# A change to a kernel

A Trainium2 kernel in raw Bass. Each change is traced through the code before it is run; then its result is given, and at the end why.

## The inputs

The reference program's inputs, by name, type and shape:

~~~text
L0_attn_x: float32 [2, 1024, 128]
L0_attn_time_mix_k: float32 [1, 1, 128]
L0_attn_time_mix_v: float32 [1, 1, 128]
L0_attn_time_mix_r: float32 [1, 1, 128]
L0_attn_time_decay: float32 [128]
L0_attn_time_first: float32 [128]
L0_attn_Wk: float32 [128, 128]
L0_attn_Wv: float32 [128, 128]
L0_attn_Wr: float32 [128, 128]
L0_attn_Wo: float32 [128, 128]
L0_ffn_Ws: float32 [128, 8]
L0_ffn_bs: float32 [8]
L0_ffn_Wg: float32 [8, 128, 344]
L0_ffn_Wu: float32 [8, 128, 344]
L0_ffn_Wd: float32 [8, 344, 128]
L1_attn_Wq: float32 [128, 128]
L1_attn_Wk: float32 [128, 128]
L1_attn_Wv: float32 [128, 128]
L1_attn_Wg: float32 [128, 128]
L1_attn_Wo: float32 [128, 128]
L1_attn_gn_w: float32 [128]
L1_attn_gn_b: float32 [128]
L1_ffn_rw1: float32 [128, 128]
L1_ffn_rb1: float32 [128]
L1_ffn_rw2: float32 [128, 8]
L1_ffn_rb2: float32 [8]
L1_ffn_we1: float32 [8, 128, 512]
L1_ffn_be1: float32 [8, 512]
L1_ffn_we2: float32 [8, 512, 128]
L1_ffn_be2: float32 [8, 128]
~~~

## The kernel

This version passes the check below. Parts that the changes do not touch are left out, as marked.

~~~python
from contextlib import ExitStack
import numpy as np
import concourse.bass as bass
from concourse import mybir
F32 = mybir.dt.float32
F32R = mybir.dt.float32r
BF16 = mybir.dt.bfloat16
I32 = mybir.dt.int32
ALU = mybir.AluOpType
ACT = mybir.ActivationFunctionType
AX = mybir.AxisListType
P = 128
NB, S = 2, 1024
T = NB * S
NT = S // P
HALF = 512
NH = S // HALF
HT = HALF // P
E, K = 8, 2
# ... lines 20 to 24 left out
KIND = {0: 0, 2: 0, 3: 1, 5: 1}
CALL = {0: 0, 2: 1, 3: 0, 5: 1}
SUB = {0: 0, 2: 1, 3: 2, 5: 3}
GRP = 4
NSB = GRP * -(-(K * S // P + E - 1) // GRP)
NS = NB * NSB
# ... lines 31 to 36 stand in the diff
          {"centre": 0, "square": 1, "root": 1, "scale": 2, "tr0": 3, "tr1": 4, "copy0": 4, "copy1": 5, "z0": 7, "z1": 8,
           "silu0": 8, "silu1": 9, "logits": 11, "pick": 12, "count": 12, "slots": 13, "tanh": 14, "weights": 15}]
HR = 4
# ... lines 40 to 47 stand in the diff
BS = WS + 2 * E
NCOL = BS + 2 * E
K_ID, K_BLOCK, K_GQ, K_GK = (P * i for i in range(4))
# ... lines 51 to 61 left out
M_MIX, M_O, M_QK, M_VG, M_RO, M_R1 = 0, 3 * P, 4 * P, 8 * P, 10 * P, 11 * P
NSQ = 12 * P
NBIAS = F1 + P
class Steps:
    def __init__(self, sem, names):
        self.sem, self.names = sem, list(names)
    def done(self, rnd, name):
        return rnd * len(self.names) + (self.names.index(name) + 1)
# ... lines 70 to 73 left out
def norm_round(f, b):
    return f * NB + b
def norm_slot(f, b):
    return b if f in KIND else 1
def build_block(nc, x_in, w0_in, w1_in, cols_in, sq_in, gn_in, const_in, bconst_in, bias_in, rope_in, decay_in, out):
    ctx = ExitStack()
    with ctx:
        def sb(name, shape, dt=F32):
            return ctx.enter_context(nc.sbuf_tensor(name, shape, dt))
        def sem(name):
            return ctx.enter_context(nc.semaphore(name))
# ... lines 85 to 89 left out
        sq = sb("sq", [P, NSQ])
# ... lines 91 to 98 left out
        xnT = sb("xnT", [P, 1 + S])
        zT = sb("zT", [P, S])
        lg = sb("lg", [P, NT * E])
        beats = sb("beats", [P, 2, NT * E * E])
        rank = sb("rank", [P, NT * E])
        pick = sb("pick", [P, K, NT * E])
# ... lines 105 to 108 left out
        count = sb("count", [P, 5, E * NT])
# ... lines 110 to 126 left out
        yg = sb("yg", [P, K, NT, P])
# ... lines 128 to 143 left out
        rw_pp, rw_aa, rw_bb = (carve(1 + S) for _ in range(3))
        rw_ex = carve(NH, 4, HALF)
# ... lines 146 to 163 left out
        bank = [ctx.enter_context(nc.psum_tensor(f"bank{i}", [P, HALF], F32)) for i in range(8)]
        up = bank[0:4]
        hT = bank[4:6]
        xT = bank[6]
        ybank = bank[7]
        ntr = bank[5:7]
        rbank = bank[4]
        zbank = bank[0:2]
# ... lines 172 to 190 left out
        SET_DVE = Steps(sem("set_dve"), ["bconst", "p1", "r1", "b1", "p2", "r2", "b2", "p3", "b3"])
        NM_DVE = Steps(sem("nm_dve"), ["sum"] + [f"{s}{i}" for s in ("cen", "var") for i in range(NH)]
                       + ["eps", "bits", "guess"] + NEWTON + [f"xn{i}" for i in range(NH)])
        NM_PE = Steps(sem("nm_pe"), [f"tr{i}" for i in range(NH)])
        NM_ACT = Steps(sem("nm_act"), [f"{s}{i}" for s in ("sq", "xnT") for i in range(NH)])
        ROUTE = ["lg", "gt", "eq", "tie", "beat", "rank", "sel", "pick0", "pick1", "picked", "two", "gap",
                 "cnt", "pre", "sum", "tile127", "tiles_i", "tiles", "end", "start", "before", "base", "slot", "mine",
                 "pos", "idx", "ended", "owner", "te", "w0", "w1"]
        RT_PE = [Steps(sem("rt0_pe"), ["logits", "count"]), Steps(sem("rt1_pe"), ["z0", "z1", "logits", "count"])]
        RT_ACT = [Steps(sem("rt0_act"), ["tanh"]), Steps(sem("rt1_act"), ["z0", "z1", "tanh"])]
        RT_DVE = [Steps(sem("rt0_dve"), ROUTE), Steps(sem("rt1_dve"), ["res"] + ROUTE)]
        ADDS = ["a0"] + [s for t in range(1, NT) for s in (f"a{t}", f"b{t - 1}")] + [f"b{NT - 1}"]
        ADD_DVE = Steps(sem("add_dve"), ADDS)
# ... lines 204 to 220 left out
        RW_SET = Steps(sem("rw_set"), [f"omm{i}" for i in range(3)] + [f"w{i}" for i in range(6)]
                       + ["neg", "pp0", "aa0", "bb0"])
        RW_EXP = Steps(sem("rw_exp"), ["exp"])
        RW_EXPS = Steps(sem("rw_exps"), [f"exp{i}" for i in range(NH)])
# ... lines 225 to 230 stand in the diff
                          ("kv", "aa", "bb", "n1", "n2", "num")]
                       + [f"{s}{i}" for i in range(NH) for s in ("rec", "wkv", "rwkv")] + [f"x{i}" for i in range(NH)])
        RE_PE = Steps(sem("re_pe"), ["proj0", "tr0", "proj1"]
                      + [s for c in range(NCH) for s in
                         [s for q in range(4) for s in [f"sc{c}_{q}"] + ([f"out{c - 1}_{q}"] if c else [])]
                         + [f"cross{c}", f"kv{c}"]
                         + ([f"tr{c + 1}"] if c + 1 < NCH else []) + ([f"proj{c + 2}"] if c + 2 < NCH else [])]
                      + [f"out{NCH - 1}_{q}" for q in range(4)])
        RO_PE = Steps(sem("ro_pe"), [s for i in range(NH) for s in (f"oT{i}", f"o{i}")])
        KT = [f"kT{{0}}_{q}" for q in range(4)] + ["qgT{0}"]
        RE_ACT = Steps(sem("re_act"), ["v0", "gate0"] + [s.format(0) for s in KT] + ["v1", "gate1"]
                       + [s for c in range(NCH) for s in
                          ([f"oc0"] if c == HT else [])
                          + ([s.format(c + 1) for s in KT] if c + 1 < NCH else [])
                          + ([f"v{c + 2}", f"gate{c + 2}"] if c + 2 < NCH else [])
                          + ([f"sq0"] if c == HT else [])])
        RO_ACT = Steps(sem("ro_act"), ["oc1", "sq1"] + [f"oT{i}" for i in range(NH)])
        GN = [["sum", "cen"], ["var", "eps", "bits", "guess"] + NEWTON, ["norm", "gw"], ["gb", "og"]]
        ROPE = ["t1_", "t2_", "qk", "qg", "kg"]
        RE_DVE = Steps(sem("re_dve"), [f"{s}0" for s in ROPE] + ["qm0"]
                       + [s for c in range(NCH) for s in
                          ([f"{n}{c + 1}" for n in ROPE] if c + 1 < NCH else [])
                          + [f"A{c}_{q}" for q in range(4)] + [f"kvm{c}", f"S{c}"]
                          + ([f"qm{c + 1}"] if c + 1 < NCH else [])
                          + ([n + "_0" for n in GN[c - HT]] if c >= HT else [])])
        RO_DVE = Steps(sem("ro_dve"), [n + "_1" for part in GN for n in part] + [f"x{i}" for i in range(NH)])
# ... lines 257 to 265 left out
            own = stage[k][:, e, :]
            return own[:, 0:WD[k]], heads(own[:, WD[k]:], CH[k], P)
# ... lines 268 to 273 stand in the diff
            first()
            for r in range(NRP):
# ... lines 276 to 281 left out
        def _(sp):
# ... lines 283 to 285 left out
            for dst, src in ((const, const_in), (colv, cols_in), (bconst_raw, bconst_in), (bias_raw, bias_in),
                             (sq, sq_in)):
                sp.dma_start(dst[:, :], src).then_inc(ld_small, 16)
# ... lines 289 to 323 left out
        def _(pe):
            mm = nc.tensor.matmul
            owners = [pe.alloc_register(f"owner{i}") for i in range(BODY)]
            ident = const[:, K_ID:K_ID + P]
            def after(steps, rnd, name):
                pe.wait_ge(steps.sem, steps.done(rnd, name))
            def norm(f, b):
                for i in range(NH):
                    norm_half(f, b, i, ntr[i])
            def norm_half(f, b, i, to):
                after(NM_DVE, norm_round(f, b), f"xn{i}")
                for t in range(HT):
                    last = nc.tensor.transpose(to[:, t * P:(t + 1) * P], xn[:, norm_slot(f, b), i * HT + t, :], ident)
                last.then_inc(NM_PE.sem, 1)
            def route(f, b):
# ... lines 339 to 353 stand in the diff
                if k == 0:
                    after(NM_ACT, norm_round(f, b), f"xnT{NH - 1}")
                src = (xnT[:, 1:1 + S], zT)[k]
                for t in range(NT):
                    if k == 1 and t % HT == 0:
                        after(RT_ACT[1], CALL[f] * NB + b, f"z{t // HT}")
                    last = mm(to[:, t * E:(t + 1) * E], src[:, t * P:(t + 1) * P],
                              colv[:, WS + k * E:WS + (k + 1) * E], start=True, stop=True)
                last.then_inc(RT_PE[k].sem, 1)
            def route_count(f, b, to):
                k = KIND[f]
                after(RT_DVE[k], CALL[f] * NB + b, "sel")
                mm(to[:, 64:128], bconst[:, B_TRI:B_TRI + P], sel[:], start=True, stop=True)
                mm(to[:, 128:192], bconst[:, B_ONE:B_ONE + P], sel[:], start=True, stop=True).then_inc(RT_PE[k].sem, 1)
            def beside(f, j):
                k, b = KIND[f], 1
                v, n, at = CALL[f] * NB + b, norm_round(f, b), BESIDE[k]
                if j in [at.get(s) for s in ("tr0", "tr1", "z0", "z1", "logits", "count")]:
                    pe.wait_ge(EX[k].xlo_ready, CALL[f] * NG + (j + 1) // GRP + 1)
                if j == at["tr0"]:
                    norm_half(f, b, 0, xT)
                if j == at["tr1"]:
                    after(NM_ACT, n, "xnT0")
                    norm_half(f, b, 1, xT)
                for i in range(NH):
# ... lines 379 to 385 stand in the diff
                    route_count(f, b, xT)
            def beside_left(f, j):
                k, b = KIND[f], 1
                v, at = CALL[f] * NB + b, BESIDE[k]
                if at["tr1"] < j <= at["tr1"] + GRP:
                    after(NM_ACT, norm_round(f, b), f"xnT{NH - 1}")
                if "z1" in at and at["z1"] < j <= at["z1"] + GRP:
                    after(RT_ACT[1], v, "z1")
                if at["count"] < j <= at["count"] + GRP:
                    after(RT_DVE[k], v, "pre")
            def experts(f):
                k = KIND[f]
                ex, ch = EX[k], CH[k]
                v0, vq = CALL[f] * NS, CALL[f] * NG
# ... lines 400 to 433 left out
                def project_down(j, i, e, pair):
                    if i % 2 == 0:
                        pe.wait_ge(ex.y_copied, CALL[f] * NS // 2 + (pair + 1))
# ... lines 437 to 503 left out
            def project(b, c):
# ... lines 505 to 511 left out
                mm(bank[1][:, 0:2 * P], xt, sq[:, M_VG:M_VG + 2 * P], start=True, stop=True).then_inc(RE_PE.sem, 1)
            def transpose(b, c):
                after(RE_DVE, b, f"kg{c}")
                for j, src in enumerate((r_qk[:, c % 2, 0:P], r_qk[:, c % 2, P:2 * P], r_qkg[:, c % 2, 0:P])):
                    last = nc.tensor.transpose(bank[2][:, j * P:(j + 1) * P], src, ident)
                last.then_inc(RE_PE.sem, 1)
            def within(b, c, q):
                after(RE_DVE, b, f"A{c}_{q}")
                for hd in range(4 * q, 4 * q + 4):
                    at = (c % HT) * P + hd * DH
                    last = mm(o[:, at:at + DH], r_A[:, c % 2, hd * P:(hd + 1) * P],
# ... lines 523 to 525 left out
            def retention_start(b):
                after(NM_ACT, norm_round(4, b), f"xnT{NH - 1}")
                if b:
                    after(RE_DVE, b - 1, f"kvm{NCH - 1}")
# ... lines 530 to 542 stand in the diff
                            within(b, c - 1, q)
                    after(RE_DVE, b, f"S{c - 1}") if c else pe.wait_ge(ret_zero, b + 1)
                    if c == HT:
                        after(RE_ACT, b, "oc0")
                    elif c == 0 and b:
                        after(RO_ACT, b - 1, "oc1")
                    mm(o[:, (c % HT) * P:(c % HT + 1) * P], r_qgT, r_S, start=True, stop=False, skip_group_check=True)\
                        .then_inc(RE_PE.sem, 1)
                    after(RE_ACT, b, f"gate{min(c + 1, NCH - 1)}")
                    mm(bank[1][:, 2 * P:3 * P], r_qkg[:, c % 2, P:2 * P], r_v[:, c % 3, :], start=True, stop=True)\
                        .then_inc(RE_PE.sem, 1)
                    if c + 1 < NCH:
# ... lines 555 to 565 stand in the diff
                    for t in range(HT):
                        last = nc.tensor.transpose(bank[3][:, t * P:(t + 1) * P], r_og[:, i, t * P:(t + 1) * P], ident)
                    last.then_inc(RO_PE.sem, 1)
                    after(RO_ACT, b, f"oT{i}")
                    for t in range(HT):
                        last = mm(bank[5 + i][:, t * P:(t + 1) * P], r_ogT[:, i, t * P:(t + 1) * P], sq[:, M_RO:M_RO + P],
# ... lines 572 to 578 left out
            norm(0, 0)
            route(0, 0)
            experts(0)
            norm(1, 0)
            after(RW_SET, 0, "bb0")
            rwkv_in(0)
            after(RW_ACT, 0, f"th{NH - 1}")
            norm(1, 1)
            rwkv_in(1)
# ... lines 588 to 609 stand in the diff
            def after(steps, rnd, name):
                act.wait_ge(steps.sem, steps.done(rnd, name))
            def run(dst, src, func, steps, **kw):
                nc.scalar.activation(dst, src, func, **kw).then_inc(steps.sem, 1)
            def split_weights(k, es):
                for e in es:
                    act.wait_ge(ld_w[e], 16 * (k + 1))
                    for dst, src in zip(w_part(k, e, 0), w_raw(k, e)):
                        nc.scalar.activation(dst, src, ACT.Copy).then_inc(split_hi, 1)
            def norm(f, b):
                norm_squares(f, b)
                norm_copy(f, b)
            def norm_squares(f, b):
                for i in range(NH):
                    after(NM_DVE, norm_round(f, b), f"cen{i}")
                    centred = xn[:, norm_slot(f, b), i * HT:(i + 1) * HT, :]
                    run(heads(squares(f)[:, i * HALF:(i + 1) * HALF], HT, P), centred, ACT.Square, NM_ACT)
            def norm_copy(f, b):
                for i in range(NH):
# ... lines 629 to 635 stand in the diff
            def route_hidden(f, b):
                if KIND[f] == 1:
                    for i in range(NH):
                        route_hidden_half(f, b, i, zbank[i])
            def route_hidden_half(f, b, i, src):
                after(RT_PE[1], CALL[f] * NB + b, f"z{i}")
                run(zT[:, i * HALF:(i + 1) * HALF], src[:], ACT.Silu, RT_ACT[1], bias=colv[:, RB1:RB1 + 1])
            def beside(f, j):
                b, at = 1, BESIDE[KIND[f]]
                if j == at["square"]:
                    norm_squares(f, b)
                for i in range(NH):
                    if j == at[f"copy{i}"]:
                        norm_copy_half(f, b, i, xT)
# ... lines 650 to 653 left out
            def route_weights(f, b):
                k = KIND[f]
                v = CALL[f] * NB + b
                after(RT_DVE[k], v, "gap")
                run(gap[:, 1, :], gap[:, 0, :], ACT.Tanh, RT_ACT[k], scale=0.5)
            def experts(f):
# ... lines 660 to 662 left out
                def split_x(q, i):
                    act.wait_ge(ex.xT_ready, vq + (q + 1))
                    nc.scalar.activation(xT_hi[:, i, :], xT[:], ACT.Copy).then_inc(ex.xhi_ready, 1)
# ... lines 666 to 672 left out
                def split_h(j, i):
                    act.wait_ge(ex.hT_ready, v0 + (j + 1 + 2))
                    act.wait_ge(ex.down_done, v0 + (j + 1))
                    nc.scalar.activation(hT_hi[:, i % HR, 0:ch * P], hT[i % 2][:, 0:ch * P], ACT.Copy).then_inc(ex.hi_ready, 1)
                def copy_y(pair, i):
                    act.wait_ge(ex.down_done, v0 + (2 * pair + 2 + HR))
                    y = ybank[:].rearrange("p (t s d) -> p t s d", t=2, s=2)
                    nc.scalar.activation(y_lo[:, i, :, :], y[:, :, 1, :], ACT.Copy).then_inc(ex.y_lo_copied, 1)
                def first():
                    split_x(0, 0)
                def body(r, is_first, is_last):
                    for i in range(BODY):
                        j, t = r * BODY + i, i % GRP
                        m = (i - 5) // 2
                        if i % 2 and (not is_first or m >= 0):
                            copy_y(r * (BODY // 2) + m, m % 2)
# ... lines 689 to 694 stand in the diff
                            split_h(j - 1, (i - 1) % BODY)
                def rest():
                    split_h(NS - 1, BODY - 1)
# ... lines 698 to 700 left out
            def rwkv_exp(b):
                for i in range(NH):
                    after(RW_DVE, b, f"e2{i}")
                    ex = rw_ex[:, i, :, :].rearrange("p a b -> p (a b)")
                    run(ex, ex, ACT.Exp, RW_EXPS)
            def rwkv_gate(b):
                if b:
                    after(RW_DVE, b - 1, f"rwkv{NH - 1}")
# ... lines 709 to 711 left out
            def copy_v(b, c):
# ... lines 713 to 717 left out
                run(r_v[:, c % 3, :], bank[1][:, 0:P], ACT.Copy, RE_ACT)
                run(r_gate[:, c, :], bank[1][:, P:2 * P], ACT.Silu, RE_ACT)
            def copy_T(b, c):
                after(RE_PE, b, f"tr{c}")
                for q in range(4):
                    run(r_kT[:, q, :], bank[2][:, P:2 * P], ACT.Copy, RE_ACT, scale=const[:, K_QUAD + q:K_QUAD + q + 1])
                run(r_qgT, bank[2][:, 2 * P:3 * P], ACT.Copy, RE_ACT)
            def copy_o(b, i):
                after(RE_PE, b, f"out{i * HT + HT - 1}_3")
                run(r_o[:, i, :], bank[7][:], ACT.Copy, (RE_ACT, RO_ACT)[i])
            def square(b, i):
                after((RE_DVE, RO_DVE)[i], b, f"cen_{i}")
                run(r_osq, r_o[:, i, :], ACT.Square, (RE_ACT, RO_ACT)[i])
            def retention_start(b):
# ... lines 732 to 738 stand in the diff
                    if c + 1 < NCH:
                        copy_T(b, c + 1)
                    if c + 2 < NCH:
# ... lines 742 to 752 stand in the diff
                    after(RO_PE, b, f"oT{i}")
                    run(r_ogT[:, i, :], bank[3][:], ACT.Copy, RO_ACT)
            act.sem_inc(EX[1].h_done, 2)
            act.wait_ge(ld_small, 16 * 5)
            norm(0, 0)
            route(0, 0)
            split_weights(0, range(E))
# ... lines 760 to 766 stand in the diff
            rwkv_gate(1)
            rwkv_exp(1)
            norm(2, 0)
# ... lines 770 to 788 stand in the diff
            nc.gpsimd.memset(ys[:, :, :, :], 0.0).then_inc(zero_made, 1)
            nc.gpsimd.memset(xnT[:, 0:1], 0.0).then_inc(zero_kept, 1)
            nc.gpsimd.memset(h[:, :, :], 0.0).then_inc(zero_kept, 1)
            pool.wait_ge(st_zero, 16 * NG)
            for f in (0, 2, 3, 5):
                k, n = KIND[f], SUB[f]
                for b in range(NB):
                    pool.wait_ge(RT_DVE[k].sem, RT_DVE[k].done(CALL[f] * NB + b, "idx"))
                    for s in range(K):
                        for t in range(NT):
                            at = bass.IndirectOffsetOnAxis(idx[:, b, s * NT + t:s * NT + t + 1], 0)
                            pool.indirect_dma_start(xs_dram[b], at, xn[:, norm_slot(f, b), t, :], None).then_inc(scatter, 16)
                    pool.wait_ge(scatter, 16 * K * NT * (NB * n + b + 1))
                    pool.sem_inc(scattered, 1)
                for b in range(NB):
                    pool.wait_ge(EX[k].ys_stored, CALL[f] * NG + (b + 1) * NG // NB + 2)
                    if NB * n + b:
                        pool.wait_ge(added, NB * n + b)
                    for t in range(NT):
                        for s in range(K):
# ... lines 809 to 822 stand in the diff
            def after(steps, rnd, name):
                dve.wait_ge(steps.sem, steps.done(rnd, name))
            def split_weights(k, es):
                for e in es:
                    for i, (dst, src, hi) in enumerate(zip(w_part(k, e, 1), w_raw(k, e), w_part(k, e, 0))):
                        dve.wait_ge(split_hi, 2 * (k * E + e) + i + 1)
                        V.tensor_tensor(dst, src, hi.bitcast(F32), ALU.subtract).then_inc(split_lo, 1)
# ... lines 830 to 849 left out
            def norm(f, b):
                for part in range(4):
                    norm_part(f, b, part)
            def norm_part(f, b, part):
                n = norm_round(f, b)
                dst = xn[:, norm_slot(f, b), :, :]
                total, var, y, t1 = (stat[:, i, :] for i in range(4))
                def step(ins):
                    ins.then_inc(NM_DVE.sem, 1)
                def half(ap, i):
                    return ap[:, i * HT:(i + 1) * HT]
                def per_token(ap):
                    return ap.unsqueeze(2).to_broadcast([P, HT, P])
                if part == 0:
                    step(V.tensor_reduce(total, x[:, b * NT:(b + 1) * NT, :], AX.X, ALU.add))
                    after(NM_DVE, n, "sum")
                    if f > 0:
                        dve.wait_ge(scattered, NB * (max(SUB[g] for g in KIND if g < f)) + norm_slot(f, b) + 1)
                    for i in range(NH):
                        rows = slice(b * NT + i * HT, b * NT + (i + 1) * HT)
                        step(V.scalar_tensor_tensor(half(dst, i), per_token(half(total, i)), -1.0 / P, x[:, rows, :],
                                                    ALU.mult, ALU.add))
                elif part == 1:
                    for i in range(NH):
                        after(NM_ACT, n, f"sq{i}")
                        src = squares(f)[:, i * HALF:(i + 1) * HALF]
                        step(V.tensor_reduce(half(var, i), heads(src, HT, P), AX.X, ALU.add))
                    after(NM_DVE, n, f"var{NH - 1}")
                    step(V.tensor_scalar(var, var, 1.0 / P, EPS, ALU.mult, ALU.add))
                elif part == 2:
                    rsqrt(NM_DVE, n, var, y, t1)
                else:
                    for i in range(NH):
                        step(V.tensor_tensor(half(dst, i), half(dst, i), per_token(half(y, i)), ALU.mult))
            def route(f, b):
# ... lines 885 to 890 stand in the diff
                    if j == at[name]:
                        norm_part(f, b, part)
                if j == at["pick"]:
                    route_pick(f, b, xT)
                if j == at["slots"]:
                    route_slots(f, b, xT)
                if j == at["weights"]:
                    route_weights(f, b)
            def route_pick(f, b, src):
                k = KIND[f]
                v = CALL[f] * NB + b
                n = norm_round(f, b)
                R = RT_DVE[k]
# ... lines 904 to 909 left out
                after(RT_PE[k], v, "logits")
                bias = colv[:, BS + k * E:BS + (k + 1) * E].unsqueeze(1).to_broadcast([P, NT, E])
                step(V.tensor_tensor(heads(lg[:], NT, E), heads(src[:, 0:NT * E], NT, E), bias, ALU.add))
# ... lines 913 to 919 stand in the diff
                tie = const[:, K_TIE:K_TIE + E * E].unsqueeze(1).to_broadcast([P, NT, E * E])
                step(V.tensor_tensor(heads(eq, NT, E * E), heads(eq, NT, E * E), tie, ALU.mult))
                after(R, v, "tie")
                step(V.tensor_tensor(gt, gt, eq, ALU.add))
                after(R, v, "beat")
                step(V.tensor_reduce(rank[:], gt.rearrange("p (a b) -> p a b", b=E), AX.X, ALU.add))
                after(R, v, "rank")
                step(V.tensor_scalar(sel[:], rank[:], 1.5, None, ALU.is_lt))
                step(V.tensor_scalar(pick[:, 0, :], rank[:], 0.0, None, ALU.is_equal))
                step(V.tensor_scalar(pick[:, 1, :], rank[:], 1.0, None, ALU.is_equal))
                after(R, v, "pick1")
                step(V.tensor_tensor(picked[:, :, :], pick[:, :, :], lg[:].unsqueeze(1).to_broadcast([P, K, NT * E]), ALU.mult))
# ... lines 932 to 935 left out
            def route_slots(f, b, src):
# ... lines 937 to 942 left out
                cnt, total, earlier, base, ahead = (count[:, i, :] for i in range(5))
# ... lines 944 to 977 left out
            def route_weights(f, b):
                k = KIND[f]
                v = CALL[f] * NB + b
                after(RT_ACT[k], v, "tanh")
                for s, sign in enumerate((0.25, -0.25)):
                    V.tensor_scalar(cw[:, b, s, :], gap[:, 1, :], sign, 0.25, ALU.mult, ALU.add).then_inc(RT_DVE[k].sem, 1)
            def experts(f):
# ... lines 985 to 987 left out
                def split_x(q, i):
                    dve.wait_ge(ex.xhi_ready, vq + (q + 1))
                    V.tensor_tensor(xT_lo[:, i, :], xT[:], xT_hi[:, i, :].bitcast(F32), ALU.subtract).then_inc(ex.xlo_ready, 1)
# ... lines 991 to 1008 left out
                def body(r, is_first, is_last):
                    for i in range(BODY):
# ... lines 1011 to 1016 left out
                        if i % GRP == 2 and not (is_last and i > GRP):
                            split_x(2 * r + i // GRP + 1, (i // GRP + 1) % 2)
                        if not is_first or i >= 1:
# ... lines 1020 to 1025 stand in the diff
                        sum_y(NS // 2 - 2 + m, NG - 1, 2 + m)
                expert_loop(dve, first, body, rest)
            def add_experts(f, b):
                for part in range(2):
                    add_part(f, b, part)
            def add_part(f, b, part):
                n = NB * SUB[f] + b
                def add(s, t):
                    V.scalar_tensor_tensor(tile(x, b, t), yg[:, s, t, :],
                                           cw[:, bass.ds(b, 1), s, t:t + 1].rearrange("p a b -> p (a b)"),
                                           tile(x, b, t), ALU.mult, ALU.add).then_inc(ADD_DVE.sem, 1)
                for t in range(part * NT // 2, (part + 1) * NT // 2):
                    dve.wait_ge(gathered[t], 16 * K * (n + 1))
                    add(0, t)
                    if t:
                        after(ADD_DVE, n, f"a{t - 1}")
                        add(1, t - 1)
                if part == 1:
                    after(ADD_DVE, n, f"a{NT - 1}")
                    add(1, NT - 1)
                    after(ADD_DVE, n, f"b{NT - 1}")
                    dve.sem_inc(added, 1)
# ... lines 1048 to 1062 left out
            def rwkv_halves(buf, i):
                s = i * HALF
                return buf[:, s:s + HALF], buf[:, s + 1:s + 1 + HALF], buf[:, s:s + 1]
            def rwkv_step(ins):
                ins.then_inc(RW_DVE.sem, 1)
            def rwkv_exponents(b):
                step = rwkv_step
                w, u = rw_v[:, 4:5], colv[:, FIRST:FIRST + 1]
                for i in range(NH):
                    e1b, e2b, e1, e2 = (rw_ex[:, i, a, :] for a in range(4))
# ... lines 1073 to 1085 left out
            def rwkv_sums(b):
                step = rwkv_step
                for i in range(NH):
                    e1b, e2b, e1, e2 = (rw_ex[:, i, a, :] for a in range(4))
# ... lines 1090 to 1092 left out
                    _, bb1, bb_start = rwkv_halves(rw_bb, i)
                    after(RW_EXPS, b, f"exp{i}")
                    after(RW_PE, b, f"v{i}")
                    if i:
                        after(RW_DVE, b, f"num{i - 1}")
                    step(V.tensor_tensor(rw_t, e2b, v, ALU.mult))
                    after(RW_DVE, b, f"kv{i}")
                    step(V.tensor_tensor_scan(aa1, e1b, rw_t, aa_start, ALU.mult, ALU.add))
                    step(V.tensor_tensor_scan(bb1, e1b, e2b, bb_start, ALU.mult, ALU.add))
                    after(RW_DVE, b, f"bb{i}")
                    step(V.tensor_tensor(num, e1, aa0, ALU.mult))
                    step(V.tensor_tensor(rw_t, e2, v, ALU.mult))
                    after(RW_DVE, b, f"n2{i}")
                    step(V.tensor_tensor(num, num, rw_t, ALU.add))
# ... lines 1107 to 1114 stand in the diff
                    after(RW_DVE, b, f"wkv{i}")
                    after(RW_ACT, b, f"th{i}")
                    step(V.scalar_tensor_tensor(wkv, rw_th[:, i * HALF:(i + 1) * HALF], 1.0, wkv, ALU.add, ALU.mult))
# ... lines 1118 to 1122 left out
                after(RW_DVE, b, f"x{NH - 1}")
                dve.sem_inc(mixed, 1)
            def re_step(ins):
                ins.then_inc(RE_DVE.sem, 1)
# ... lines 1127 to 1143 left out
            def head_norm(b, i, part):
                tag = f"_{i}"
                D, A = ((RE_DVE, RE_ACT), (RO_DVE, RO_ACT))[i]
# ... lines 1147 to 1164 left out
                elif part == 2:
                    step(V.tensor_tensor(og, o, per_head(y), ALU.mult))
                    after(D, b, "norm" + tag)
# ... lines 1168 to 1171 left out
                    after(D, b, "gb" + tag)
                    step(V.tensor_tensor(og_t, og_t, r_gate[:, i * HT:(i + 1) * HT, :], ALU.mult))
            def retention_start(b):
# ... lines 1175 to 1183 stand in the diff
                        after(RE_PE, b, f"sc{c}_{q}")
                        step(V.tensor_tensor(r_A[:, c % 2, q * HALF:(q + 1) * HALF], score[q][:],
                                             decay[:, q * HALF:(q + 1) * HALF], ALU.mult))
                    after(RE_PE, b, f"kv{c}")
                    step(V.tensor_tensor(r_kv, bank[1][:, 2 * P:3 * P], const[:, K_BLOCK:K_BLOCK + P], ALU.mult))
                    after(RE_DVE, b, f"kvm{c}")
                    if c == 0:
                        dve.wait_ge(ret_zero, b + 1)
                    step(V.scalar_tensor_tensor(r_S, r_S, const[:, K_G128:K_G128 + 1], r_kv, ALU.mult, ALU.add))
                    if c + 1 < NCH:
# ... lines 1194 to 1203 stand in the diff
            def retention_end(b):
                for i in range(NH):
                    after(RO_PE, b, f"o{i}")
# ... lines 1207 to 1238 left out
            norm(0, 0)
            route(0, 0)
# ... lines 1241 to 1248 stand in the diff
            rwkv_sums(0)
# ... lines 1250 to 1282 stand in the diff
    gamma = 1.0 - 2.0 ** (-5.0 - np.arange(H, dtype=np.float64))
    head = gamma[p // DH]
# ... lines 1285 to 1350 left out
~~~

## The check

Each version is built for the chip and then run in the instruction-level simulator with its race detector on. The run must end, and the outputs must be finite and agree with the reference within bounds. A version can fail by a data race, a semaphore race, a deadlock, NaN or inf, wrong values, a read of memory that it has not written, or a refusal by the build. The simulator fills memory that was never written with NaN and refuses most reads of bytes that still belong to an earlier tile.

## Change 1, to the kernel above

~~~diff
--- before.py
+++ after.py
@@ -31,6 +31,7 @@
 NG = NS // GRP
 BODY = 2 * GRP
 NR = NS // BODY
+NEXT = {0: 1, 2: 3, 3: 4}
 NRP = 2
 BESIDE = [{"centre": 0, "square": 1, "root": 1, "scale": 2, "tr0": 3, "tr1": 4, "copy0": 4, "copy1": 5, "logits": 7,
            "pick": 8, "count": 8, "slots": 9, "tanh": 10, "weights": 11},
@@ -40,8 +41,9 @@
 LAG = 3
 H, DH = 16, 8
 NCH = S // P
-NORM_AT = [2, 0]
 EPS = 1e-5
+BETWEEN = [(4, 1, {"add": 0, "centre": 2, "tr": NCH - 2}),
+           (5, 0, {"centre": 0, "tr": 3, "z": 4, "logits": 5, "pick": 6, "count": 6, "slots": 7, "tanh": 7})]
 RSQRT_MAGIC = float(0x5F3759DF)
 MIX, DECAY, FIRST, RB1 = 0, 3, 4, 5
 WS = 6
@@ -225,6 +227,7 @@
         RW_PE = Steps(sem("rw_pe"), [f"{s}{i}" for s in "krv" for i in range(NH)])
         RW_OUT = Steps(sem("rw_out"), [f"o{i}" for i in range(NH)])
         RW_POOL = Steps(sem("rw_pool"), [f"{s}{i}" for i in range(NH) for s in ("d1", "den")])
+        RW_DEN = Steps(sem("rw_den"), RW_POOL.names)
         RW_ACT = Steps(sem("rw_act"), [f"th{i}" for i in range(NH)])
         RW_DVE = Steps(sem("rw_dve"), [f"{s}{i}" for i in range(NH) for s in ("pp", "e1b", "e2b", "p", "e1", "e2")]
                        + [f"{s}{i}" for i in range(NH) for s in
@@ -268,6 +271,13 @@
         def group(slots, q):
             b, g = divmod(q, NG // NB)
             return slots[b].rearrange("(j p) d -> p j d", p=P)[:, g * GRP:(g + 1) * GRP, :]
+        def transposed(f, b):
+            return yg[:, 0, :, :].rearrange("p a b -> p (a b)") if (f, b) == (5, 0) else xnT[:, 1:1 + S]
+        def compared(f, b):
+            if (f, b) == (5, 0):
+                half = yg[:, 1, :, :].rearrange("p a b -> p (a b)")
+                return half[:, 0:NT * E * E], half[:, NT * E * E:2 * NT * E * E]
+            return beats[:, 0, :], beats[:, 1, :]
         def squares(f):
             return beats[:, :, :].rearrange("p a b -> p (a b)") if f in (1, 2) else zT[:]
         def expert_loop(eng, first, body, rest):
@@ -339,15 +349,13 @@
                 route_logits(f, b)
                 route_count(f, b, rbank)
             def route_logits(f, b):
-                if (f, b) == (5, 0):
-                    after(RE_DVE, NB - 1, f"kvm{NCH - 1}")
                 if KIND[f] == 1:
                     after(NM_ACT, norm_round(f, b), f"xnT{NH - 1}")
                     for i in range(NH):
-                        route_hidden(f, i, zbank[i])
+                        route_hidden(f, b, i, zbank[i])
                 route_scores(f, b, rbank)
-            def route_hidden(f, i, to):
-                mm(to[:], sq[:, M_R1:M_R1 + P], xnT[:, 1 + i * HALF:1 + (i + 1) * HALF], start=True, stop=True)\
+            def route_hidden(f, b, i, to):
+                mm(to[:], sq[:, M_R1:M_R1 + P], transposed(f, b)[:, i * HALF:(i + 1) * HALF], start=True, stop=True)\
                     .then_inc(RT_PE[1].sem, 1)
             def route_scores(f, b, to):
                 k = KIND[f]
@@ -379,7 +387,7 @@
                     if j == at.get(f"z{i}"):
                         if i:
                             after(RT_ACT[1], v, f"z{i - 1}")
-                        route_hidden(f, i, xT)
+                        route_hidden(f, b, i, xT)
                 if j == at["logits"]:
                     route_scores(f, b, xT)
                 if j == at["count"]:
@@ -530,13 +538,13 @@
                 project(b, 0)
                 transpose(b, 0)
                 project(b, 1)
-            def retention(b, f_next, b_next):
+            def retention(b):
                 for c in range(NCH):
                     after(RE_ACT, b, f"qgT{c}")
                     after(RE_DVE, b, f"qm{c}")
                     for q in range(4):
-                        if c == NCH - 1 and q == 2:
-                            after(NM_ACT, norm_round(f_next, b_next), f"xnT{NH - 1}")
+                        if c and q >= 2:
+                            between_left(b, c - 1)
                         mm(score[q][:], r_kT[:, q, :], r_qm.rearrange("p a b -> p (a b)"),
                            start=True, stop=True).then_inc(RE_PE.sem, 1)
                         if c:
@@ -555,11 +563,33 @@
                         transpose(b, c + 1)
                     if c + 2 < NCH:
                         project(b, c + 2)
-                    if c == NCH - 2:
-                        after(RE_DVE, b, f"A{c}_3")
-                        norm(f_next, b_next)
+                    between(b, c)
                 for q in range(4):
                     within(b, NCH - 1, q)
+            def between(b, c):
+                f_next, b_next, at = BETWEEN[b]
+                if c in [at.get(s) for s in ("tr", "z", "logits", "count")]:
+                    after(RE_DVE, b, f"A{c}_3")
+                if c == at["tr"]:
+                    norm(f_next, b_next)
+                if c == at.get("z"):
+                    for i in range(NH):
+                        route_hidden(f_next, b_next, i, ntr[i])
+                if c == at.get("logits"):
+                    route_scores(f_next, b_next, ntr[1])
+                if c == at.get("count"):
+                    route_count(f_next, b_next, ntr[1])
+            def between_left(b, c):
+                f_next, b_next, at = BETWEEN[b]
+                if c == at["tr"]:
+                    after(NM_ACT, norm_round(f_next, b_next), f"xnT{NH - 1}")
+                v = CALL.get(f_next, 0) * NB + b_next
+                if c == at.get("z"):
+                    after(RT_ACT[1], v, f"z{NH - 1}")
+                if c == at.get("logits"):
+                    after(RT_DVE[1], v, "lg")
+                if c == at.get("count"):
+                    after(RT_DVE[1], v, "pre")
             def retention_end(b):
                 for i in range(NH):
                     after(RE_DVE if i == 0 else RO_DVE, b, f"og_{i}")
@@ -588,22 +618,19 @@
             rwkv_out(0)
             after(RW_ACT, 1, f"th{NH - 1}")
             norm(2, 0)
-            route_logits(2, 0)
+            route(2, 0)
             rwkv_out(1)
-            route_count(2, 0, rbank)
             experts(2)
             norm(3, 0)
             route(3, 0)
             experts(3)
             norm(4, 0)
             retention_start(0)
-            retention(0, 4, 1)
+            retention(0)
             retention_start(1)
             retention_end(0)
-            retention(1, 5, 0)
-            route_logits(5, 0)
+            retention(1)
             retention_end(1)
-            route_count(5, 0, rbank)
             experts(5)
         @block.scalar
         def _(act):
@@ -629,7 +656,7 @@
                     norm_copy_half(f, b, i, ntr[i])
             def norm_copy_half(f, b, i, src):
                 after(NM_PE, norm_round(f, b), f"tr{i}")
-                run(xnT[:, 1 + i * HALF:1 + (i + 1) * HALF], src[:], ACT.Copy, NM_ACT)
+                run(transposed(f, b)[:, i * HALF:(i + 1) * HALF], src[:], ACT.Copy, NM_ACT)
             def route(f, b):
                 route_hidden(f, b)
                 route_weights(f, b)
@@ -689,6 +716,8 @@
                         silu(j, i)
                         if isinstance(r, int) and r < NRP:
                             beside(f, j)
+                        if is_last and i == 4 and f in NEXT:
+                            norm_squares(NEXT[f], 0)
                         if t == 2 and not (is_last and i > GRP):
                             split_x(2 * r + i // GRP + 1, (i // GRP + 1) % 2)
                         if not is_first or i >= 1:
@@ -732,7 +761,7 @@
                 copy_v(b, 0)
                 copy_T(b, 0)
                 copy_v(b, 1)
-            def retention(b, f_next, b_next):
+            def retention(b):
                 for c in range(NCH):
                     if c == HT:
                         copy_o(b, 0)
@@ -742,11 +771,19 @@
                         copy_v(b, c + 2)
                     if c == HT:
                         square(b, 0)
-                    if c == NORM_AT[b]:
-                        norm_squares(f_next, b_next)
-                    elif c == NCH - 2:
-                        norm_copy(f_next, b_next)
+                    between(b, c)
                 copy_o(b, 1)
+            def between(b, c):
+                f_next, b_next, at = BETWEEN[b]
+                if c == at["centre"]:
+                    norm_squares(f_next, b_next)
+                if c == at["tr"]:
+                    norm_copy(f_next, b_next)
+                if c == at.get("z"):
+                    for i in range(NH):
+                        route_hidden_half(f_next, b_next, i, ntr[i])
+                if c == at.get("tanh"):
+                    route_weights(f_next, b_next)
             def retention_end(b):
                 square(b, 1)
                 for i in range(NH):
@@ -760,7 +797,7 @@
             experts(0)
             after(RW_SET, 0, "omm2")
             nc.scalar.activation(rw_v[:, 3:4], colv[:, DECAY:DECAY + 1], ACT.Exp).then_inc(RW_EXP.sem, 1)
-            norm(1, 0)
+            norm_copy(1, 0)
             rwkv_exp(0)
             rwkv_gate(0)
             norm(1, 1)
@@ -770,19 +807,19 @@
             route(2, 0)
             experts(2)
             act.wait_ge(EX[0].down_done, 2 * NS + HR)
-            split_weights(1, range(E))
-            norm(3, 0)
-            route(3, 0)
+            norm_copy(3, 0)
+            split_weights(1, range(E // 2))
+            route_hidden(3, 0)
+            split_weights(1, range(E // 2, E))
+            route_weights(3, 0)
             experts(3)
-            norm(4, 0)
+            norm_copy(4, 0)
             retention_start(0)
-            retention(0, 4, 1)
+            retention(0)
             retention_start(1)
             retention_end(0)
-            retention(1, 5, 0)
-            route_hidden(5, 0)
+            retention(1)
             retention_end(1)
-            route_weights(5, 0)
             experts(5)
         @block.gpsimd
         def _(pool):
@@ -809,14 +846,13 @@
                             at = bass.IndirectOffsetOnAxis(idx[:, b, s * NT + t:s * NT + t + 1], 0)
                             pool.indirect_dma_start(yg[:, s, t, :], None, ys_dram[b], at).then_inc(gathered[t], 16)
                 if f == 0:
-                    for b in range(NB):
-                        for i in range(NH):
-                            den, e1, e2 = (rw_ex[:, i, a, :] for a in range(1, 4))
-                            pool.wait_ge(RW_DVE.sem, RW_DVE.done(b, f"bb{i}"))
-                            nc.gpsimd.tensor_tensor(den, e1, rw_bb[:, i * HALF:(i + 1) * HALF], ALU.mult)\
-                                .then_inc(RW_POOL.sem, 1)
-                            pool.wait_ge(RW_POOL.sem, RW_POOL.done(b, f"d1{i}"))
-                            nc.gpsimd.tensor_tensor(den, den, e2, ALU.add).then_inc(RW_POOL.sem, 1)
+                    for i in range(NH):
+                        den, e1, e2 = (rw_ex[:, i, a, :] for a in range(1, 4))
+                        pool.wait_ge(RW_DVE.sem, RW_DVE.done(0, f"bb{i}"))
+                        nc.gpsimd.tensor_tensor(den, e1, rw_bb[:, i * HALF:(i + 1) * HALF], ALU.mult)\
+                            .then_inc(RW_POOL.sem, 1)
+                        pool.wait_ge(RW_POOL.sem, RW_POOL.done(0, f"d1{i}"))
+                        nc.gpsimd.tensor_tensor(den, den, e2, ALU.add).then_inc(RW_POOL.sem, 1)
         @block.vector
         def _(dve):
             V = nc.vector
@@ -885,6 +921,11 @@
                 route_pick(f, b, rbank)
                 route_slots(f, b, rbank)
                 route_weights(f, b)
+            def ahead(f, i):
+                if i in (1, 2):
+                    add_part(f, 0, i - 1)
+                elif f in NEXT and 3 <= i < 7:
+                    norm_part(NEXT[f], 0, i - 3)
             def beside(f, j):
                 b, at = 1, BESIDE[KIND[f]]
                 for part, name in enumerate(("centre", "square", "root", "scale")):
@@ -913,7 +954,7 @@
                 after(R, v, "lg")
                 one = heads(lg[:], NT, E).unsqueeze(3).to_broadcast([P, NT, E, E])
                 other = heads(lg[:], NT, E).unsqueeze(2).to_broadcast([P, NT, E, E])
-                gt, eq = beats[:, 0, :], beats[:, 1, :]
+                gt, eq = compared(f, b)
                 step(V.tensor_tensor(heads(gt, NT, E, E), other, one, ALU.is_gt))
                 step(V.tensor_tensor(heads(eq, NT, E, E), other, one, ALU.is_equal))
                 after(R, v, "eq")
@@ -1020,6 +1061,8 @@
                             split_h(j - 1, (i - 1) % BODY)
                         if isinstance(r, int) and r < NRP:
                             beside(f, j)
+                        if is_last:
+                            ahead(f, i)
                 def rest():
                     split_h(NS - 1, BODY - 1)
                     for m in range(2):
@@ -1107,8 +1150,14 @@
             def rwkv_out(b):
                 step = rwkv_step
                 for i in range(NH):
-                    wkv, den = rw_ex[:, i, 0, :], rw_ex[:, i, 1, :]
-                    after(RW_POOL, b, f"den{i}")
+                    wkv, den, e1, e2 = (rw_ex[:, i, a, :] for a in range(4))
+                    if b:
+                        V.tensor_tensor(den, e1, rwkv_halves(rw_bb, i)[0], ALU.mult).then_inc(RW_DEN.sem, 1)
+                        after(RW_DEN, 0, f"d1{i}")
+                        V.tensor_tensor(den, den, e2, ALU.add).then_inc(RW_DEN.sem, 1)
+                        after(RW_DEN, 0, f"den{i}")
+                    else:
+                        after(RW_POOL, 0, f"den{i}")
                     step(V.reciprocal(den, den))
                     after(RW_DVE, b, f"rec{i}")
                     step(V.tensor_tensor(wkv, wkv, den, ALU.mult))
@@ -1175,9 +1224,22 @@
                 V.memset(r_S, 0.0).then_inc(ret_zero, 1)
                 rotate(b, 0)
                 mask(b, 0)
-            def retention(b, f_next, b_next):
+            def between(b, c):
+                f_next, b_next, at = BETWEEN[b]
+                if "add" in at and at["add"] <= c < at["add"] + 2:
+                    add_part(3, b_next, c - at["add"])
+                elif at["centre"] <= c < at["centre"] + 4:
+                    norm_part(f_next, b_next, c - at["centre"])
+            def between_first(b, c):
+                f_next, b_next, at = BETWEEN[b]
+                if c == at.get("pick"):
+                    route_pick(f_next, b_next, ntr[1])
+                if c == at.get("slots"):
+                    route_slots(f_next, b_next, ntr[1])
+            def retention(b):
                 step = re_step
                 for c in range(NCH):
+                    between_first(b, c)
                     if c + 1 < NCH:
                         rotate(b, c + 1)
                     for q in range(4):
@@ -1194,10 +1256,7 @@
                         mask(b, c + 1)
                     if c >= HT:
                         head_norm(b, 0, c - HT)
-                    if f_next == 4 and c < NORM_AT[b]:
-                        add_part(3, b_next, c)
-                    elif NORM_AT[b] <= c < NORM_AT[b] + 4:
-                        norm_part(f_next, b_next, c - NORM_AT[b])
+                    between(b, c)
             def head_norm_end(b):
                 for part in range(4):
                     head_norm(b, 1, part)
@@ -1241,8 +1300,6 @@
             split_weights(0, range(E))
             experts(0)
             rwkv_setup()
-            add_experts(0, 0)
-            norm(1, 0)
             rwkv_exponents(0)
             add_experts(0, 1)
             norm(1, 1)
@@ -1250,33 +1307,27 @@
             rwkv_out(0)
             rwkv_exponents(1)
             norm(2, 0)
+            route(2, 0)
             rwkv_sums(1)
             rwkv_out(1)
-            route(2, 0)
             experts(2)
-            split_weights(1, range(E))
-            add_experts(2, 0)
-            norm(3, 0)
+            split_weights(1, range(E // 2))
+            route(3, 0)
+            split_weights(1, range(E // 2, E))
             add_experts(2, 1)
-            route(3, 0)
             experts(3)
             dve.wait_ge(ld_ret, 16 * 3)
-            add_experts(3, 0)
-            norm(4, 0)
             retention_start(0)
-            retention(0, 4, 1)
+            retention(0)
             retention_start(1)
             head_norm_end(0)
             retention_end(0)
-            retention(1, 5, 0)
+            retention(1)
             head_norm_end(1)
-            route_pick(5, 0, rbank)
+            route_weights(5, 0)
             retention_end(1)
-            route_slots(5, 0, rbank)
-            route_weights(5, 0)
             experts(5)
-            for b in range(NB):
-                add_experts(5, b)
+            add_experts(5, 1)
 def constants():
     f32 = np.float32
     p = np.arange(P)
~~~

### Trace

1. Hunks in order.
   - `NEXT` and `BETWEEN` are added; `NORM_AT` goes.
   - `RW_DEN` is a new semaphore with the four names of `RW_POOL`.
   - `transposed` and `compared` put round (5,0) in `yg[:,0]` and `yg[:,1]`.
   - PE: the (5,0) hidden, score and count matmuls go inside `retention(1)`, into `ntr` (banks 5, 6). `between_left` guards scores q>=2. `route_count(2,0)` moves before `rwkv_out(1)`.
   - ACT: `norm_squares(NEXT[f],0)` runs in the last expert body at i=4. The weight split is halved. `between` is added.
   - Pool: the denominator is computed for b=0 only.
   - DVE: `ahead` puts the adds and norm of batch 0 into the last body. The b=1 denominator moves to DVE. `route(2,0)` precedes `rwkv_sums(1)`. (5,0) routing is placed at c=6 and c=7.

2. Sizes of the new views. `yg` is [P,2,8,128], so each half flattens to 1024 columns, which equals S for `transposed`. NT*E*E is 512, so `compared` takes 0:512 and 512:1024. Both fit, and `yg` is fp32 by `sb`'s default.

3. Is `yg` free during `retention(1)`? Gather (3,1) is consumed by `add_part(3, 1, ...)` at c=0,1 of `retention(0)`, ending with `after(ADD_DVE, n, f"b{NT - 1}")`. DVE's norm (5,0) follows, then PE transposes, then ACT's copy into `yg[:,0]`, each behind a semaphore. The next gather (5,0) follows Pool's wait for `idx` of that round. `idx` lies behind logits (hence z, which read `yg[:,0]`) and behind `rank` (which read `yg[:,1]`). Ordered on both sides.

4. `ahead` numbers. NSB=24, NS=48, NG=12, NR=6. The last body is j=40..47. At i=1,2 DVE waits on `gathered[t]`, and Pool's gather of batch 0 needs `ys_stored` at 6+2=8 of the call's count, covering batch 0's six groups (j up to 23). Pool also waits `added` >= NB*n: for f=2 that is 2, for f=3 it is 4 (`add_experts(2, 1)` stands before `experts(3)`), for f=5 it is 6. Each is reached before the last body. The gather of batch 1 waits 2n+1, which part 1 of the ahead add supplies.

5. Does the norm overwrite an `xn` slot still being scattered? For f=1: slot 1, wait 0+1+1=2. For f=3: slot 0, wait 2+0+1=3. For f=4: slot 1, wait 4+1+1=6. For (5,0): slot 0, wait 4+0+1=5. Each value is the scatter that last read that slot. Pool issues both scatters before the gather the ahead add needs, so no cycle arises.

6. DVE against ACT in the last body. DVE finishes part 0 at i=3. ACT at i=4 runs `silu(44)`, then waits `cen`, then runs `split_h(43)`. DVE at i=4 needs `split_h(43)`'s high half before its `ahead`, and reaches part 1 afterwards, which needs `sq`. ACT needs only DVE's i=3 work, and, on the printed lines, DVE's i=3 needs ACT only through `split_h(42)`, issued at ACT's i=3. No loop.

7. Scratch for those squares. f=1 uses `beats`; the route (0,1) that used it reached `gap`, which ACT awaited. f=3 and f=4 use `zT`; for f=4 the (3,1) scores read it before `lg`, also ahead of `gap`. Closed by `after(RT_DVE[k], v, "gap")`.

8. Since xn is ready earlier, can PE's `norm(3, 0)` write bank 5 or 6 while the experts still read them? j=47 has its hidden transpose in `hT[1]`, bank 5. The last down product consumes the split halves of that bank, and `up` needs the split of `xT`. PE's rest lines are left out, but those products need `hT_hi` and its low half as operands. Bank 7 is last read by copy_y and sum_y; `rwkv_in(0)` still follows `bb0`, and retention's cross waits `ret_zero`, both issued by DVE after its experts.

9. The Pool removal. For b=1, DVE writes den over e2b. Its readers kv and the bb scan are finished by `after(RW_DVE, b, f"bb{i}")` in `rwkv_sums`. The second op waits d1, and the reciprocal waits den. `RW_DEN` is incremented only in that call, so its round 0 values 1..4 match. num is covered because `rec0` counts past `num1`. The operands are SBUF fp32, legal on VectorE.

10. `route(2,0)` ahead of `rwkv_sums(1)`: PE waits `sel`, DVE supplies it, and PE's `rwkv_out(1)` comes after, so no cycle. Does `rwkv_out(1)` overwrite bank 4? The earlier code kept logits in `rbank` across `rwkv_out(1)` until DVE read them, so that bank is not its output. Scatter (2,0) can now run beside the second rwkv; it reads xn slot 0, and rwkv's inputs come through `xnT`. SP's loads for the next experts and the carved buffers are left out, so whether such a load shares bytes with `rw_ex` cannot be read here.

11. Retention b=0. Adds at c=0,1; norm parts at c=2..5; ACT squares at c=2; transposes and copy at c=6. PE at c=7, q=2 waits for `xnT1`. These are the earlier positions.

12. Retention b=1, first trips. DVE part 0 at c=0, ACT squares at c=0, part 3 at c=3. PE's `between(1,3)` waits `A3_3` and then xn. DVE needs kv3, already issued, so it arrives. ACT copies at c=3 after `copy_T(4)`. At c=4, q=2, PE waits `xnT1`, then overwrites the `score` banks.

13. Middle trips. At c=4, after `A4_3`, z0 and z1 go to banks 5 and 6. ACT first does `square(1,0)`, which needs only DVE's c=4 end, then reads z. At c=5, q=2, PE waits `z1`. After `A5_3` the scores go to bank 6. DVE's c=6 opens with `route_pick`, whose logits are already issued. PE at c=6, q=2 waits `lg` before rewriting. `zT`'s earlier squares were consumed by part 1 before xn.

14. Last trips. After `A6_3`, PE waits `sel` and writes count into bank 6. DVE's c=7 opens with `route_slots`; PE at c=7, q=2 waits `pre`, the same release `beside_left` uses. ACT's tanh at c=7 needs `gap` from c=6. `route_weights(5, 0)` on DVE comes after `head_norm_end(1)`. The Trainium skill's PSUM page calls for guarding shared banks by bank and quadrant; these waits do that for banks 5 and 6, the whole bank each time.

15. Round order. Norm rounds stay (1,0),(1,1),(2,0)...(5,0),(5,1) on DVE, PE and ACT. (5,0) is RT round 2 on all three. Weight splits run e=0..3 then 4..7, so `split_hi` targets stay monotone. ACT's first half follows `norm_copy(3,0)`, which needs no DVE split. No deadlock.

16. Weighing. No printed line shows a fault. The riskiest new access is the (5,0) routing in bank 6 between scores, closed by `between_left` with `z1`, `lg` and `pre`. What remains is the unseen carved memory under earlier loads. The forecast is a pass.

Verdict before the run: it passes the check (chance of passing: 75 in 100).

### Result

The version passed the check.

## Why change 1 passed

A near version failed with a data race:

~~~text
RaceCondition: Single-core race (core 0)
WRITE(beats) without proper synchronization with prior op READ(beats) which is PE instruction #2993, but this WRITE is only synchronized with PE instructions through #2987.
Prior Instruction I-8798 :  PE Matmult out=[dt.float32@bank4_set:[[512, 128], [1, 512]]] in=[dt.float32@beats_set:[[1024, 128], [1, 512]], dt.float32@arena_set+3072:[[9344, 128], [1, 128]]] start_tensor_calc=True stop_tensor_calc=True tile_size=(128, 128) tile_position=(0, 0)  update:S[re_pe]++1
[cut]
~~~

From that version to this one:

~~~diff
--- before.py
+++ after.py
@@ -274,4 +274,9 @@
         def transposed(f, b):
             return yg[:, 0, :, :].rearrange("p a b -> p (a b)") if (f, b) == (5, 0) else xnT[:, 1:1 + S]
+        def compared(f, b):
+            if (f, b) == (5, 0):
+                half = yg[:, 1, :, :].rearrange("p a b -> p (a b)")
+                return half[:, 0:NT * E * E], half[:, NT * E * E:2 * NT * E * E]
+            return beats[:, 0, :], beats[:, 1, :]
         def squares(f):
             return beats[:, :, :].rearrange("p a b -> p (a b)") if f in (1, 2) else zT[:]
@@ -950,5 +955,5 @@
                 one = heads(lg[:], NT, E).unsqueeze(3).to_broadcast([P, NT, E, E])
                 other = heads(lg[:], NT, E).unsqueeze(2).to_broadcast([P, NT, E, E])
-                gt, eq = beats[:, 0, :], beats[:, 1, :]
+                gt, eq = compared(f, b)
                 step(V.tensor_tensor(heads(gt, NT, E, E), other, one, ALU.is_gt))
                 step(V.tensor_tensor(heads(eq, NT, E, E), other, one, ALU.is_equal))
~~~

The riskiest move is running `route_pick(5, 0)` inside `retention(1)`, at `"pick": 6`, through `between_first`. The near version's message shows that `beats` then holds a live matmul operand. A PE matmul writing bank 4 and updating `re_pe` reads 512 columns of `beats` as its moving operand. This matches `mm(score[q][:], r_kT[:, q, :], r_qm.rearrange("p a b -> p (a b)")`, so `r_qm` likely lies in `beats`; its declaration is left out.

With `gt, eq = beats[:, 0, :], beats[:, 1, :]`, `route_pick` writes `beats` once `after(RT_PE[k], v, "logits")` passes. The score matmuls of the same trip are issued after those logits, so that wait does not cover them. The message gives synchronisation only through #2987, against the read #2993. The cut message does not print the writer. The read is printed with no offset, so it covers `beats[:, 0, :]`, the half that `gt` writes and `eq` does not, and the two versions differ only in where `gt` and `eq` lie.

`gt, eq = compared(f, b)` sends round (5, 0) to `yg[:, 1]`. Its last earlier readers are `add(1, t)` of `add_part(3, 1, ...)` on DVE in `retention(0)`. Its next writer, the gather, follows Pool's wait for `idx`.

In the kernel before the change, `route_pick(5, 0, rbank)` followed `retention(1)`, in which DVE had waited for every `sc{c}_{q}`. The deciding rule, that an unordered write against a read is a race, comes from the message.

The trace in hindsight. The forecast was right. The lines that decide are covered by steps 2 and 3: the `yg` halves fit, and `yg[:,1]` is free until the gather behind `idx`. The trace did not see why `compared` exists. No step notices that `beats` feeds the score matmuls, and step 16 named bank 6 as riskiest.

Step 6's "DVE's i=3 needs ACT only through `split_h(42)`" rests on left-out lines. Steps 8 and 10 also lean on left-out lines (the experts' rest, the carved buffers). For this program the pass settles the simulator's view of the bank, deadlock and carved-memory doubts; it says nothing about a chip.

To carry over. When a phase is moved to run beside another, check whether its scratch buffer is shared with an operand of the phase it now overlaps, and whether its waits cover the matmuls that read that operand.
